# A change to a kernel

A Trainium2 kernel in raw Bass. Each change is traced through the code before it is run; then its result is given, and at the end why.

## The inputs

From the reference program:

~~~python
kernel_name = 'mk_flamingo_gated_d1_seqx_r4_2eb7bf'
~~~

The reference program's inputs, by name, type and shape:

~~~text
x: float32 [16, 256, 512]
ctx_2048: float32 [16, 256, 512]
g_xattn: float32 [1]
g_ffn: float32 [1]
L0_xattn_Wq: float32 [512, 2048]
L0_xattn_Wk: float32 [512, 2048]
L0_xattn_Wv: float32 [512, 2048]
L0_xattn_Wo: float32 [2048, 512]
L0_ffn_w_gate: float32 [2048, 512]
L0_ffn_w_up: float32 [2048, 512]
L0_ffn_w_down: float32 [512, 2048]
L0_ffn_ln_weight: float32 [2048]
~~~

## The kernel

This version passes the check below. Parts that the changes do not touch are left out, as marked.

~~~python
from contextlib import ExitStack
import numpy as np
import concourse.bass as bass
from concourse import mybir
F32 = mybir.dt.float32
F16 = mybir.dt.float16
BF16 = mybir.dt.bfloat16
I32 = mybir.dt.int32
U32 = mybir.dt.uint32
ALU = mybir.AluOpType
ACT = mybir.ActivationFunctionType
AX = mybir.AxisListType
ALL_MAX = bass.bass_isa.ReduceOp.max
ALL_ADD = bass.bass_isa.ReduceOp.add
P = 128
HI, LO = 0, 1
PAIRS = ((HI, HI), (HI, LO), (LO, HI))
LN_EPS, QUANT_EPS, RMS_EPS = 1e-5, 1e-5, 1e-6
QP = 127.0
MAGIC = 1.5 * 2.0 ** 23
EXP_BITS = 0x7F800000
# ... lines 22 to 29 stand in the diff
    HD = P
    NH = HD_ALL // HD
    NT = S // P
    KT = D // P
    Q = 4
    NQ = NH // Q
# ... lines 36 to 38 left out
    with ExitStack() as ctx:
        def sb(name, shape, dt):
            return ctx.enter_context(nc.sbuf_tensor(name, shape, dt))
        def sem(name):
            return ctx.enter_context(nc.semaphore(name))
        w_sb = {n: sb(f"w_{n}", [P, 2, KT * HD_ALL], F16) for n in "kqvo"}
        w_view = {n: w_sb[n][:, :, :].rearrange("p a (t n) -> p a t n", t=KT) for n in "kqv"}
        wo_view = w_sb["o"][:, :, :].rearrange("p a (h n) -> p a h n", h=NH)
        w_f32 = {n: w_sb[n][:, :, :].rearrange("p a n -> p (a n)").bitcast(F32) for n in "kqvo"}
# ... lines 48 to 54 stand in the diff
        resid = sb("resid", [P, NT, D], F32)
        split = sb("split", [P, NT, 2, D], F16)
        QK = sb("QK", [P, 2, 2, 2 * S], F16)
        Pf = sb("Pf", [P, 2, NT, S], F32)
# ... lines 59 to 64 stand in the diff
        wscl = sb("wscl", [P, 4], F32)
        gsb = sb("gsb", [P, 2], F32)
        kqk = sb("kqk", [P, 2], F32)
        cmax = sb("cmax", [P, 4], F32)
        bscl = sb("bscl", [P, 8], F32)
# ... lines 70 to 76 stand in the diff
        ssc = sb("ssc", [P, 2, NT], F32)
        rinv = sb("rinv", [P, 2, NT], F32)
        ps = [ctx.enter_context(nc.psum_tensor(f"ps{i}", [P, 512], F32)) for i in range(8)]
# ... lines 80 to 86 stand in the diff
        gate_in, gate_tanh, konst_a, konst_done = sem("gate_in"), sem("gate_tanh"), sem("konst_a"), sem("konst_done")
        ident_zero, ident_done, power_done = sem("ident_zero"), sem("ident_done"), sem("power_done")
        x_in, c_in, resid_in, x1_out = sem("x_in"), sem("c_in"), sem("resid_in"), sem("x1_out")
        bn_done, mv_done, veps_done, rstd_done, rs_done = (sem(n) for n in ("bn_done", "mv_done", "veps_done", "rstd_done", "rs_done"))
        xn_done, split_hi, split_lo = sem("xn_done"), sem("split_hi"), sem("split_lo")
        cmax_done, call_done, cclip_done, cexp_done, cscl_done = (sem(n) for n in ("cmax_done", "call_done", "cclip_done", "cexp_done", "cscl_done"))
        nscl_done, bscl_done, oscl_done = sem("nscl_done"), sem("bscl_done"), sem("oscl_done")
        turned, turned_out = sem("turned"), sem("turned_out")
        qk_done, qk_hi, qk_lo = sem("qk_done"), sem("qk_hi"), sem("qk_lo")
        v_done, v_hi, v_lo = sem("v_done"), sem("v_hi"), sem("v_lo")
        s_done, mx_done, nb_done, exp_done = sem("s_done"), sem("mx_done"), sem("nb_done"), sem("exp_done")
        ssc_done, rinv_done, p_hi, p_lo = sem("ssc_done"), sem("rinv_done"), sem("p_hi"), sem("p_lo")
        pt_done, pt_out, pv_done, o_hi, o_lo = (sem(n) for n in ("pt_done", "pt_out", "pv_done", "o_hi", "o_lo"))
        y_done, y_out = sem("y_done"), sem("y_out")
        dve_passed, pool_passed = sem("dve_passed"), sem("pool_passed")
        block = ctx.enter_context(nc.Block())
        x_tiles = x.rearrange("b (t p) d -> b p t d", p=P)
        c_tiles = ctxt.rearrange("b (t p) d -> b p t d", p=P)
# ... lines 105 to 113 stand in the diff
        def wait(e, s, v):
            if not isinstance(v, int) or v > 0:
                e.wait_ge(s, v)
        def run(e, head_step, finish):
            def quad(b, k, first_quad=False, last=False):
                for i in range(Q):
                    n = b * NH + k * Q + i
                    head_step(n, b, k, i, first_quad, (not last or first_is_zero(k)))
            def first_is_zero(k):
                return isinstance(k, int) and k == 0
# ... lines 124 to 133 stand in the diff
            finish()
        NALL = NB * NH
        def back(k, i, by):
            if isinstance(k, int) and k == 0:
                return (i - by) % NH
# ... lines 139 to 148 stand in the diff
                sp.dma_start(resid[:, :, :], x_tiles[b]).then_inc(resid_in, 16)
# ... lines 150 to 190 stand in the diff
            def ctxt_max(b):
# ... lines 192 to 209 stand in the diff
                for t in range(NT):
                    wait(act, xn_done, NT * b + t + 1)
                    wait(act, turned, 2 * NT * b - NT + t + 1)
                    nc.scalar.activation(split[:, t, HI, :], xraw[:, t, :], ACT.Copy).then_inc(split_hi, 1)
            def split_c(b):
                for t in range(NT):
                    wait(act, cscl_done, b + 1)
                    wait(act, turned, 2 * NT * b + t + 1)
                    nc.scalar.activation(split[:, t, HI, :], craw[:, t, :], ACT.Copy, scale=cmax[:, 3:4]).then_inc(split_hi, 1)
            def v_unit(u, group):
# ... lines 220 to 246 stand in the diff
                for t in range(NT):
                    last = nc.scalar.activation(Pf[:, i % 2, t, :], Sp[i % 2][:, t * S:(t + 1) * S], ACT.Exp,
                                                bias=nb_[:, i % 2, t:t + 1], scale=bscl[:, 0:1],
                                                accum_out=ssum[:, i % 2, t:t + 1])
                last.then_inc(exp_done, 1)
            def pt_copy(n):
                wait(act, pt_done, n + 1)
                wait(act, pv_done, n)
                nc.scalar.activation(PT[:, :, :, :].rearrange("p a t q -> p (a t q)"), PTp16[:, :], ACT.Copy).then_inc(pt_out, 1)
            def qk_high(n, i):
                wait(act, qk_done, n + 1)
                wait(act, s_done, n - 1)
                nc.scalar.activation(QK[:, i % 2, HI, :], QKp[i % 2][:, :], ACT.Copy, scale=PROJ_SCALE).then_inc(qk_hi, 1)
            def o_high(n, h):
                wait(act, pv_done, n + 1)
                nc.scalar.activation(OT[:, bass.ds(h, 1), HI, :].rearrange("p a q -> p (a q)"), Op[:, 0:S], ACT.Copy,
                                     scale=1.0 / PROB_SCALE).then_inc(o_hi, 1)
            def head_step(n, b, k, i, first_quad, with_v):
                live = lambda lag: not first_quad or i >= lag
                quad0 = isinstance(k, int)
                last_batch = isinstance(b, int) and b == NB - 1
                if i > 0:
                    qk_high(n - 1, i - 1)
# ... lines 270 to 289 stand in the diff
                    o_high(n - 4, NH - 4 + lag)
                    if lag < 2:
                        softmax(n - 2, n % 2)
                    if lag < 3:
# ... lines 294 to 296 left out
        def _(dve):
            def x_stats(b):
                wait(dve, x_in, 16 * (b + 1))
                for t in range(NT):
                    nc.vector.bn_stats(bn[:, t, :], xraw[:, t, :]).then_inc(bn_done, 1)
                for t in range(NT):
                    wait_apart(dve, bn_done, NT * b + t + 1, dve_passed)
                    nc.vector.bn_aggr(mv[:, t, :], bn[:, t, :]).then_inc(mv_done, 1)
                for t in range(NT):
                    wait(dve, mv_done, NT * b + t + 1)
                    nc.vector.tensor_scalar_add(mv[:, t, 1:2], mv[:, t, 1:2], LN_EPS).then_inc(veps_done, 1)
            def norm_x(b):
                for t in range(NT):
                    wait(dve, rstd_done, NT * b + t + 1)
                    nc.vector.tensor_scalar_mul(rstd[:, t, 1:2], rstd[:, t, 0:1], LN_SCALE).then_inc(rs_done, 1)
                for t in range(NT):
# ... lines 313 to 322 stand in the diff
                nc.vector.tensor_scalar(scl.bitcast(I32), exp2.bitcast(I32), -1.0, float((254 + TOP) << 23),
                                        ALU.mult, ALU.add).then_inc(s_done_, 1)
            def ctxt_max(b):
                wait(dve, c_in, 16 * (b + 1))
                nc.vector.tensor_reduce(cmax[:, 0:1], craw[:, :, :], AX.XY, ALU.max, apply_absolute_value=True).then_inc(cmax_done, 1)
            def ctxt_scale(b):
                power_of_two(cmax[:, 1:2], bscl[:, 6:7], cmax[:, 2:3], cmax[:, 3:4],
                             (call_done, cclip_done, cexp_done, cscl_done), b + 1)
            def next_scales(b):
                wait(dve, konst_done, 2)
                wait(dve, cexp_done, b + 1)
                wait(dve, bscl_done, 2 * b)
                nc.vector.tensor_scalar(bscl[:, 3:4], cmax[:, 2:3], kqk[:, 0:1], None, ALU.mult).then_inc(nscl_done, 1)
                nc.vector.tensor_scalar(bscl[:, 5:6], cmax[:, 2:3], kqk[:, 1:2], None, ALU.mult).then_inc(nscl_done, 1)
# ... lines 337 to 340 left out
            def split_c_low(b):
                for t in range(NT):
                    wait(dve, split_hi, 2 * NT * b + NT + t + 1)
                    nc.vector.scalar_tensor_tensor(split[:, t, LO, :], craw[:, t, :], cmax[:, 3:4], split[:, t, HI, :],
                                                   ALU.mult, ALU.subtract).then_inc(split_lo, 1)
            def turn_out(b, which):
                for t in range(NT):
                    wait(dve, turned, 2 * NT * b + which * NT + t + 1)
                    par = b % 2
                    dst = xcT[:, bass.ds(par, 1), which, :, :, t * P:(t + 1) * P].rearrange("p o a k q -> p (o a k) q")
                    nc.vector.tensor_copy(dst, MISC[t][:, :].bitcast(F16).rearrange("p (a q) -> p a q", q=P)).then_inc(turned_out, 1)
            def v_low(u, group):
# ... lines 353 to 389 stand in the diff
            norm_x(0)
            ctxt_scale(0)
# ... lines 392 to 408 stand in the diff
                wait(dve, mx_done, n + 1)
                nc.vector.tensor_scalar(nb_[:, i % 2, :], mx[:, i % 2, :], bscl[:, 1:2], None, ALU.mult).then_inc(nb_done, 1)
            def probabilities(n, i):
# ... lines 412 to 421 left out
                for t in range(NT):
                    last = nc.vector.scalar_tensor_tensor(Ps[:, i % 2, LO, t, :], Pf[:, i % 2, t, :], rinv[:, i % 2, t:t + 1],
                                                          Ps[:, i % 2, HI, t, :], ALU.mult, ALU.subtract)
                last.then_inc(p_lo, 1)
            def qk_low(n, i):
                wait(dve, qk_hi, n + 1)
                nc.vector.scalar_tensor_tensor(QK[:, i % 2, LO, :], QKp[i % 2][:, :], PROJ_SCALE, QK[:, i % 2, HI, :],
                                               ALU.mult, ALU.subtract).then_inc(qk_lo, 1)
            def o_low(n, h):
                wait(dve, o_hi, n + 1)
                at = lambda part: OT[:, bass.ds(h, 1), part, :].rearrange("p a q -> p (a q)")
                nc.vector.scalar_tensor_tensor(at(LO), Op[:, 0:S], 1.0 / PROB_SCALE, at(HI), ALU.mult, ALU.subtract).then_inc(o_lo, 1)
            def output(b):
                wait(dve, resid_in, 16 * (b + 1))
                for t in range(NT):
                    wait(dve, y_done, NT * b + t + 1)
                    nc.vector.scalar_tensor_tensor(resid[:, t, :], MISC[t][:, :], bscl[:, 2:3], resid[:, t, :],
                                                   ALU.mult, ALU.add).then_inc(y_out, 1)
# ... lines 440 to 445 stand in the diff
                if live(4):
                    o_low(n - 4, back(k, i, 4))
                if live(2):
                    probabilities(n - 2, i)
                if live(1):
                    if quad0 and i == 1:
# ... lines 452 to 482 stand in the diff
                    o_low(n - 4, NH - 4 + lag)
                    if lag < 2:
                        probabilities(n - 2, n % 2)
                    if lag < 1:
                        row_max(n - 1, (n - 1) % 2)
                output(NB - 1)
# ... lines 489 to 508 stand in the diff
                for kt in range(KT):
                    for pw, pm in PAIRS:
                        last = nc.tensor.matmul(
                            QKp[i % 2][:, side * S:(side + 1) * S],
                            w[:, pw, kt, bass.ds(h * P, P)],
                            xcT[:, bass.ds(par, 1), side, pm, kt, :].rearrange("p a q -> p (a q)"),
                            start=(kt == 0 and (pw, pm) == PAIRS[0]), stop=(kt == KT - 1 and (pw, pm) == PAIRS[-1]))
                return last
            def v_tiles(u, b, group, tenant):
# ... lines 518 to 536 left out
            def turn_probs(n, i):
                wait(pe, p_lo, n + 1)
                wait(pe, pt_out, n)
                for part in (HI, LO):
                    for kt in range(NT):
                        for t in range(NT):
                            at = (part * NT + kt) * S + t * P
                            last = nc.tensor.transpose(PTp16[:, at:at + P], Ps[:, i % 2, part, t, kt * P:(kt + 1) * P], ident[:, :])
                last.then_inc(pt_done, 1)
            def values(n, h):
                wait(pe, pt_out, n + 1)
                wait(pe, o_lo, n)
                for kt in range(NT):
                    for pv, pp in PAIRS:
                        last = nc.tensor.matmul(Op[:, 0:S], V[:, pv, kt, bass.ds(h * P, P)], PT[:, pp, kt, :],
# ... lines 552 to 558 stand in the diff
                    for h in range(NH):
                        for po, pw in PAIRS:
                            last = nc.tensor.matmul(MISC[t][:, :], OT[:, h, po, t * P:(t + 1) * P], wo_view[:, pw, h, :],
# ... lines 562 to 571 stand in the diff
                quad0 = isinstance(k, int)
                last_batch = isinstance(b, int) and b == NB - 1
# ... lines 574 to 601 stand in the diff
                    turn_probs(n - 3, (n - 3) % 2)
                    if lag < 1:
                        scores(n - 1, (n - 1) % 2)
                    values(n - 3, NH - 3 + lag)
                output(NB - 1, (v_lo, NT * (NB * NQ - 1)))
            run(pe, head_step, finish)
def feed_forward(nc, x1, gate, w_gate, w_up, w_down, ln_weight, out):
    T, D = x1.shape
    I = w_gate.shape[0]
    KD, KI = D // P, I // P
    TILES = T // P
    CH = 512
    NC = I // CH
    GROUP = 8
    XS = 6
    assert (KD, NC, KI) == (4, 4, 16) and TILES % 2 == 0
    with ExitStack() as ctx:
        def sb(name, shape, dt):
            return ctx.enter_context(nc.sbuf_tensor(name, shape, dt))
        def sem(name):
            return ctx.enter_context(nc.semaphore(name))
# ... lines 623 to 636 left out
        junk = sb("junk", [P, 2, CH], BF16)
        hq = sb("hq", [P, 2, I], BF16)
        hT = sb("hT", [P, KI, P], BF16)
        ident = sb("identb", [P, P], BF16)
        cst = sb("cst", [P, 3], F32)
        xdq = sb("xdq", [P, 2, 2], F32)
        gsb = sb("gsb2", [P, 2], F32)
# ... lines 644 to 652 left out
        wsum_done, wpart_done, wtot_done, wmean_done, winv_done, wdq_done = (sem(n) for n in (
# ... lines 654 to 661 left out
        h_turned, hT_done, y_done, y_out, stored = (sem(n) for n in ("h_turned", "hT_done", "fy_done", "fy_out", "stored"))
        block = ctx.enter_context(nc.Block())
        w_dram = [w_gate.rearrange("(t p) n -> p t n", p=P), w_up.rearrange("(t p) n -> p t n", p=P),
# ... lines 665 to 671 left out
        def wait(e, s, v):
            if not isinstance(v, int) or v > 0:
                e.wait_ge(s, v)
# ... lines 675 to 732 left out
                nc.gpsimd.tensor_tensor(xst[:, i, 8:9], xst[:, i, 15:16], cst[:, 1:2], ALU.pow).then_inc(xs_done["rstd"], 1)
# ... lines 734 to 741 left out
                nc.gpsimd.tensor_tensor(hst[:, i, 10:11], hst[:, i, 9:10], cst[:, 1:2], ALU.pow).then_inc(hs_done["rstd"], 1)
# ... lines 743 to 837 left out
        def _(dve):
            def weight_stats(j):
                dve.wait_ge(nat_in[j], 16)
                nc.vector.tensor_reduce(wsum[:, j, :], nat[:, j % 2, :].rearrange("p (a n) -> p a n", a=KI), AX.X, ALU.add,
                                        apply_absolute_value=True).then_inc(wsum_done, 1)
                dve.wait_ge(wsum_done, j + 1)
                nc.vector.tensor_reduce(wst[:, j, 0:1], wsum[:, j, :], AX.X, ALU.add).then_inc(wpart_done, 1)
            def weight_scale(j):
                dve.wait_ge(wtot_done, j + 1)
                nc.vector.tensor_scalar(wst[:, j, 2:3], wst[:, j, 1:2], 1.0 / (I * D), QUANT_EPS, ALU.mult, ALU.max).then_inc(wmean_done, 1)
                dve.wait_ge(wmean_done, j + 1)
                nc.vector.reciprocal(wst[:, j, 3:4], wst[:, j, 2:3]).then_inc(winv_done, 1)
                if j == 2:
                    dve.wait_ge(gate_tanh, 1)
                    nc.vector.tensor_scalar(wst[:, j, 4:5], wst[:, j, 2:3], gsb[:, 1:2], 1.0 / QP, ALU.mult, ALU.mult).then_inc(wdq_done, 1)
                else:
                    nc.vector.tensor_scalar_mul(wst[:, j, 4:5], wst[:, j, 2:3], 1.0 / QP).then_inc(wdq_done, 1)
# ... lines 855 to 865 left out
            def x_stats(t, i):
                S_ = xs_done
                col = lambda a: xst[:, i, a:a + 1]
                slot = x1t[:, bass.ds(t % XS, 1), :].rearrange("p a d -> p (a d)")
                wait(dve, x1_in, 16 * (t + 1))
                nc.vector.bn_stats(xst[:, i, 0:6], slot).then_inc(S_["bn"], 1)
# ... lines 872 to 893 left out
                nc.vector.tensor_scalar(col(12), col(11), col(8), QP, ALU.mult, ALU.mult).then_inc(S_["scale"], 1)
# ... lines 895 to 931 left out
                nc.vector.tensor_scalar(col(14), col(13), col(10), QP, ALU.mult, ALU.mult).then_inc(S_["scale"], 1)
# ... lines 933 to 1062 left out
def program(nc, x, ctxt, g_xattn, g_ffn, wq, wk, wv, wo, w_gate, w_up, w_down, ln_weight, out):
    NB, S, D = x.shape
# ... lines 1065 to 1082 left out
~~~

## The check

Each version is built for the chip and then run in the instruction-level simulator with its race detector on. The run must end, and the outputs must be finite and agree with the reference within bounds. A version can fail by a data race, a semaphore race, a deadlock, NaN or inf, wrong values, a read of memory that it has not written, or a refusal by the build. The simulator fills memory that was never written with NaN and refuses most reads of bytes that still belong to an earlier tile. The race detector takes semaphore waits and drains, with what follows from them, as order. Queue order serves between TensorE's matmuls and transposes, except in the row-tile case below; on another engine it does not order a compute instruction's write after an earlier compute instruction's read, whatever the distance. It also counts as data races, when nothing orders them, two engines on one PSUM bank and 32-partition quadrant, reads included; two matmuls from different row tiles of one tiling mode into one bank and quadrant; and two Pool instructions in which different Q7 cores both read or both write the same 16 partitions, the cores being counted from each operand's start partition. A wait on an engine's compute instruction covers its earlier compute instructions. Most reads of SBUF or PSUM bytes last written under another tensor's name are refused, padding included.

## Change 1, to the kernel above

~~~diff
--- before.py
+++ after.py
@@ -22,8 +22,10 @@
 TOP = 14
 LN_SCALE = 2.0 ** 11
 PROJ_SCALE = 2.0 ** -24
+V_SCALE = 2.0 ** -19
 PROB_SCALE = 2.0 ** 14
 TINY = 1e-30
+NORM_FLOOR = 2.0 ** -50
 def attention(nc, x, ctxt, gate, wq, wk, wv, wo, x1):
     NB, S, D = x.shape
     HD_ALL = wq.shape[1]
@@ -48,7 +50,7 @@
         VO = sb("VO", [P, 2, 2 * NT * HD_ALL], F16)
         V = VO[:, 0, :].rearrange("p (a t n) -> p a t n", a=2, t=NT)
         OT = VO[:, 1, :].rearrange("p (h a q) -> p h a q", h=NH, a=2)
-        vo_f32 = VO[:, :, :].rearrange("p a n -> p (a n)").bitcast(F32)
+        OT_f32 = VO[:, 1, :].bitcast(F32)
         xcT = sb("xcT", [P, 2, 2, 2, KT, S], F16)
         xraw = sb("xraw", [P, NT, D], F32)
         craw = sb("craw", [P, NT, D], F32)
@@ -59,6 +61,7 @@
         Ps = sb("Ps", [P, 2, 2, NT, S], F16)
         PT = sb("PT", [P, 2, NT, S], F16)
         ident = sb("ident", [P, P], F16)
+        wpart = sb("wpart", [P, 4, 4], F32)
         wmax = sb("wmax", [P, 4], F32)
         wall = sb("wall", [P, 4], F32)
         wexp = sb("wexp", [P, 4], F32)
@@ -70,7 +73,7 @@
         bn = sb("bn", [P, NT, 6], F32)
         mv = sb("mv", [P, NT, 2], F32)
         rstd = sb("rstd", [P, NT, 2], F32)
-        power = sb("power", [P, 1], F32)
+        power = sb("power", [P, 2], F32)
         mx = sb("mx", [P, 2, NT], F32)
         nb_ = sb("nb_", [P, 2, NT], F32)
         ssum = sb("ssum", [P, 2, NT], F32)
@@ -80,7 +83,8 @@
         QKp, Sp, PTp, Op, MISC = ps[0:2], ps[2:4], ps[4], ps[5], ps[6:8]
         PTp16 = PTp[:, :].bitcast(F16)
         w_in = {n: sem(f"w_in_{n}") for n in "kqvo"}
-        wo_half_in = sem("wo_half_in")
+        wpart_done, wsq_done, wtot_done = sem("wpart_done"), sem("wsq_done"), sem("wtot_done")
+        wo_scaled, wo_hi, wo_lo = sem("wo_scaled"), sem("wo_hi"), sem("wo_lo")
         wmax_done, wall_done, wscl_done = sem("wmax_done"), sem("wall_done"), sem("wscl_done")
         wclip_done, wexp_done = sem("wclip_done"), sem("wexp_done")
         whi_done, wlo_done = sem("whi_done"), sem("wlo_done")
@@ -105,9 +109,17 @@
         x1_tiles = x1.rearrange("b (t p) d -> b p t d", p=P)
         w_dram = {n: w.rearrange("(t p) n -> p t n", p=P) for n, w in (("k", wk), ("q", wq), ("v", wv))}
         wo_dram = wo.rearrange("(h p) n -> p h n", p=P)
-        w_stage = {"k": w_f32["o"], "v": w_f32["q"], "q": vo_f32, "o": w_f32["o"]}
-        ORDER = "kvqo"
-        HALF = NH // 2
+        ORDER = "vkqo"
+        CHUNKS, CW = 4, KT * 512
+        STAGE = {"v": "o", "k": "q", "q": "o"}
+        def staged(n, c):
+            return w_f32[STAGE[n]][:, c * CW:(c + 1) * CW].rearrange("p (t n) -> p t n", t=KT)
+        def split_of(n, part, c):
+            return w_view[n][:, part, :, c * 512:(c + 1) * 512]
+        def wo_slot(s):
+            return OT_f32[:, (s % 2) * CW:(s % 2 + 1) * CW]
+        def wo_split(part, c):
+            return w_sb["o"][:, part, c * CW:(c + 1) * CW]
         def wait_apart(e, s, v, passed):
             wait(e, s, v)
             e.sem_inc(passed, 1)
@@ -124,10 +136,13 @@
             quad(0, 0, first_quad=True)
             with e.Fori(1, NQ) as k:
                 quad(0, k)
-            with e.Fori(1, NB - 1) as b:
+            with e.Fori(1, NB - 2) as b:
                 quad(b, 0)
                 with e.Fori(1, NQ) as k:
                     quad(b, k)
+            quad(NB - 2, 0)
+            with e.Fori(1, NQ) as k:
+                quad(NB - 2, k)
             quad(NB - 1, 0, last=True)
             with e.Fori(1, NQ) as k:
                 quad(NB - 1, k, last=True)
@@ -139,10 +154,13 @@
             return k * Q + (i - by)
         @block.sync
         def _(sp):
-            def load_raw(b):
+            def load_x(b):
+                wait(sp, split_lo, 2 * NT * b - NT)
+                wait(sp, split_hi, 2 * NT * b - NT)
+                sp.dma_start(xraw[:, :, :], x_tiles[b]).then_inc(x_in, 16)
+            def load_c(b):
                 wait(sp, split_lo, 2 * NT * b)
                 wait(sp, split_hi, 2 * NT * b)
-                sp.dma_start(xraw[:, :, :], x_tiles[b]).then_inc(x_in, 16)
                 sp.dma_start(craw[:, :, :], c_tiles[b]).then_inc(c_in, 16)
             def load_resid(b):
                 wait(sp, x1_out, 16 * b)
@@ -150,41 +168,54 @@
             def store_x1(b):
                 wait(sp, y_out, NT * (b + 1))
                 sp.dma_start(x1_tiles[b], resid[:, :, :]).then_inc(x1_out, 16)
+            def load_weight(n):
+                for c in range(CHUNKS):
+                    if n == "q":
+                        sp.wait_ge(whi_done, c + 1)
+                        sp.wait_ge(wlo_done, c + 1)
+                    sp.dma_start(staged(n, c), w_dram[n][:, :, c * 512:(c + 1) * 512]).then_inc(w_in[n], 16)
+            load_x(0)
+            load_c(0)
             sp.dma_start(gsb[:, 0:1], gate.rearrange("(a n) -> a n", a=1).to_broadcast([P, 1])).then_inc(gate_in, 16)
-            load_raw(0)
-            for n in ORDER[:3]:
-                sp.dma_start(w_stage[n].rearrange("p (t n) -> p t n", t=KT), w_dram[n]).then_inc(w_in[n], 16)
-            load_resid(0)
-            sp.wait_ge(whi_done, 1)
-            sp.wait_ge(wlo_done, 1)
-            sp.dma_start(w_stage["o"].rearrange("p (h n) -> p h n", h=NH), wo_dram).then_inc(w_in["o"], 16)
-            for half in range(2):
-                sp.wait_ge(whi_done, 3 + half)
-                sp.wait_ge(wlo_done, 3 + half)
-                sp.wait_ge(wmax_done, 4)
-                sp.dma_start(vo_f32[:, 4096:8192].rearrange("p (h n) -> p h n", h=HALF),
-                             wo_dram[:, half * HALF:(half + 1) * HALF, :]).then_inc(wo_half_in, 16)
-            load_raw(1)
-            with sp.Fori(1, NB - 1) as b:
-                load_raw(b + 1)
+            for n in "vkq":
+                load_weight(n)
+            load_x(1)
+            for s in range(2 * CHUNKS):
+                if 2 <= s < 6:
+                    sp.wait_ge(wsq_done, CHUNKS + s - 1)
+                elif s >= 6:
+                    sp.wait_ge(wo_lo, s - 5)
+                c = s % CHUNKS
+                sp.dma_start(wo_slot(s).rearrange("p (h n) -> p h n", h=Q), wo_dram[:, c * Q:(c + 1) * Q, :]).then_inc(w_in["o"], 16)
+                if s == 3:
+                    load_c(1)
+                    load_resid(0)
+            load_x(2)
+            load_c(2)
+            with sp.Fori(1, NB - 2) as b:
+                load_x(b + 2)
+                load_c(b + 2)
                 store_x1(b - 1)
                 load_resid(b)
-            store_x1(NB - 2)
-            load_resid(NB - 1)
+            for b in (NB - 2, NB - 1):
+                store_x1(b - 1)
+                load_resid(b)
             store_x1(NB - 1)
             sp.wait_ge(x1_out, 16 * NB)
         @block.gpsimd
         def _(pool):
             nc.gpsimd.memset(ident[:, :], 0.0).then_inc(ident_zero, 1)
-            nc.gpsimd.memset(power[:, :], -0.5).then_inc(power_done, 1)
+            nc.gpsimd.memset(power[:, 0:1], -0.5).then_inc(power_done, 1)
+            nc.gpsimd.memset(power[:, 1:2], 0.5).then_inc(power_done, 1)
             pool.wait_ge(ident_zero, 1)
             nc.gpsimd.affine_select(out=ident[:, :], in_=ident[:, :], compare_op=ALU.not_equal, fill=1.0, base=0,
                                     pattern=[[-1, P]], channel_multiplier=1).then_inc(ident_done, 1)
-            pool.wait_ge(power_done, 1)
-            def normalise(b):
+            pool.wait_ge(power_done, 2)
+            def x_rstd(b):
                 for t in range(NT):
                     wait(pool, veps_done, NT * b + t + 1)
-                    nc.gpsimd.tensor_tensor(rstd[:, t, 0:1], mv[:, t, 1:2], power[:, :], ALU.pow).then_inc(rstd_done, 1)
+                    nc.gpsimd.tensor_tensor(rstd[:, t, 0:1], mv[:, t, 1:2], power[:, 0:1], ALU.pow).then_inc(rstd_done, 1)
+            def split_x_low(b):
                 for t in range(NT):
                     wait(pool, split_hi, 2 * NT * b + t + 1)
                     nc.gpsimd.tensor_tensor(split[:, t, LO, :], xraw[:, t, :], split[:, t, HI, :], ALU.subtract).then_inc(split_lo, 1)
@@ -192,18 +223,37 @@
                 wait(pool, cexp_done, b)
                 wait_apart(pool, cmax_done, b + 1, pool_passed)
                 nc.gpsimd.partition_all_reduce(cmax[:, 1:2], cmax[:, 0:1], P, ALL_MAX).then_inc(call_done, 1)
-            def weight_max(j):
+            def weight_bound(j):
                 pool.wait_ge(wmax_done, j + 1)
-                nc.gpsimd.partition_all_reduce(wall[:, j:j + 1], wmax[:, j:j + 1], P, ALL_MAX).then_inc(wall_done, 1)
+                if ORDER[j] in "kq":
+                    nc.gpsimd.partition_all_reduce(wall[:, j:j + 1], wmax[:, j:j + 1], P, ALL_MAX).then_inc(wall_done, 1)
+                else:
+                    nc.gpsimd.partition_all_reduce(wmax[:, j:j + 1], wmax[:, j:j + 1], P, ALL_ADD).then_inc(wtot_done, 1)
+                    pool.wait_ge(wtot_done, j // 3 + 1)
+                    nc.gpsimd.tensor_tensor(wall[:, j:j + 1], wmax[:, j:j + 1], power[:, 1:2], ALU.pow).then_inc(wall_done, 1)
+            def wo_low(c):
+                pool.wait_ge(wo_hi, c + 1)
+                nc.gpsimd.tensor_tensor(wo_split(LO, c), wo_slot(c), wo_split(HI, c), ALU.subtract).then_inc(wo_lo, 1)
+            def for_next(b, second):
+                split_x_low(b + 1)
+                ctxt_max(b + 1)
+                if second:
+                    x_rstd(b + 2)
             ctxt_max(0)
-            normalise(0)
+            x_rstd(0)
+            split_x_low(0)
             for j in range(4):
-                weight_max(j)
+                weight_bound(j)
+            x_rstd(1)
+            wo_low(0)
+            split_x_low(1)
+            for c in range(1, CHUNKS):
+                wo_low(c)
             ctxt_max(1)
-            normalise(1)
-            with pool.Fori(1, NB - 1) as b:
-                ctxt_max(b + 1)
-                normalise(b + 1)
+            x_rstd(2)
+            with pool.Fori(1, NB - 2) as b:
+                for_next(b, True)
+            for_next(NB - 2, False)
         @block.scalar
         def _(act):
             def split_x(b):
@@ -220,27 +270,44 @@
                 for t in range(NT):
                     wait(act, v_done, NT * u + t + 1)
                     nc.scalar.activation(V[:, HI, t, bass.ds(group * 512, 512)], MISC[t][:, :], ACT.Copy,
-                                         scale=PROJ_SCALE).then_inc(v_hi, 1)
-            def split_weight(j):
+                                         scale=V_SCALE).then_inc(v_hi, 1)
+            def weight_squares(j, c, junk, junk_free):
                 n = ORDER[j]
+                act.wait_ge(w_in[n], 16 * (c + 1))
+                if junk_free:
+                    act.wait_ge(wsq_done, junk_free)
+                src = wo_slot(c) if n == "o" else w_f32[STAGE[n]][:, c * CW:(c + 1) * CW]
+                nc.scalar.activation(junk, src, ACT.Square, accum_out=wpart[:, j, c:c + 1]).then_inc(wsq_done, 1)
+            def split_weight(j, c):
                 act.wait_ge(wscl_done, j + 1)
-                if n == "o":
-                    for half in range(2):
-                        act.wait_ge(wo_half_in, 16 * (half + 1))
-                        nc.scalar.activation(w_sb["o"][:, HI, half * 4096:(half + 1) * 4096], vo_f32[:, 4096:8192], ACT.Copy,
-                                             scale=wscl[:, j:j + 1]).then_inc(whi_done, 1)
-                else:
-                    if n == "q":
-                        act.wait_ge(wlo_done, 2)
-                    nc.scalar.activation(w_sb[n][:, HI, :], w_stage[n], ACT.Copy, scale=wscl[:, j:j + 1]).then_inc(whi_done, 1)
+                if j == 2:
+                    act.wait_ge(wlo_done, 2 * CHUNKS)
+                nc.scalar.activation(split_of(ORDER[j], HI, c), staged(ORDER[j], c), ACT.Copy, scale=wscl[:, j:j + 1]).then_inc(whi_done, 1)
+            def split_wo(c):
+                s = CHUNKS + c
+                act.wait_ge(w_in["o"], 16 * (s + 1))
+                act.wait_ge(wscl_done, 4)
+                nc.scalar.activation(wo_slot(s), wo_slot(s), ACT.Copy, scale=wscl[:, 3:4]).then_inc(wo_scaled, 1)
+                act.wait_ge(wo_scaled, c + 1)
+                act.wait_ge(wlo_done, 3 * CHUNKS)
+                nc.scalar.activation(wo_split(HI, c), wo_slot(s), ACT.Copy).then_inc(wo_hi, 1)
+            split_x(0)
+            weight_squares(0, 0, w_sb["v"][:, HI, 0:CW].bitcast(BF16), 0)
+            split_c(0)
+            for c in range(1, CHUNKS):
+                weight_squares(0, c, w_sb["v"][:, HI, c * CW:(c + 1) * CW].bitcast(BF16), 0)
             act.wait_ge(gate_in, 16)
             nc.scalar.activation(gsb[:, 1:2], gsb[:, 0:1], ACT.Tanh).then_inc(gate_tanh, 1)
-            split_x(0)
-            split_c(0)
-            for j in range(4):
-                split_weight(j)
+            for c in range(CHUNKS):
+                split_weight(0, c)
             for u in range(3):
                 v_unit(u, u)
+            for c in range(CHUNKS):
+                split_weight(1, c)
+            for c in range(CHUNKS):
+                weight_squares(3, c, Ps[:, :, :, :, :].rearrange("p b a t k -> p (b a t k)").bitcast(BF16), CHUNKS + c if c else 0)
+            for c in range(CHUNKS):
+                split_weight(2, c)
             def softmax(n, i):
                 wait(act, nb_done, n + 1)
                 wait(act, p_lo, n - 1)
@@ -270,20 +337,23 @@
                 if live(4):
                     if i == 0 and not quad0:
                         wait(act, y_done, NT * b)
+                        if isinstance(b, int) and b == 0:
+                            act.wait_ge(wo_lo, CHUNKS)
                     o_high(n - 4, back(k, i, 4))
                 if live(2):
                     softmax(n - 2, i % 2)
                 if live(3):
                     pt_copy(n - 3)
+                if quad0 and i == 3 and not last_batch:
+                    split_c(b + 1)
                 if i == 3:
                     qk_high(n, i)
                     if with_v:
                         v_unit(b * NQ + k + 3, 3 if quad0 else k - 1)
-                if quad0 and not last_batch:
-                    if i == 1:
-                        split_x(b + 1)
-                    if i == 2:
-                        split_c(b + 1)
+                if first_quad:
+                    split_wo(i)
+                if quad0 and i == 0 and not last_batch:
+                    split_x(b + 1)
             def finish():
                 for lag in range(LAG + 1):
                     n = NALL + lag
@@ -313,10 +383,10 @@
                     wait(dve, rs_done, NT * b + t + 1)
                     nc.vector.tensor_scalar(xraw[:, t, :], xraw[:, t, :], mv[:, t, 0:1], rstd[:, t, 1:2],
                                             ALU.subtract, ALU.mult).then_inc(xn_done, 1)
-            def power_of_two(src, clipped, exp2, scl, sems, count):
+            def power_of_two(src, clipped, exp2, scl, sems, count, floor=TINY):
                 all_done, clip_done, e_done, s_done_ = sems
                 wait(dve, all_done, count)
-                nc.vector.tensor_scalar_max(clipped, src, TINY).then_inc(clip_done, 1)
+                nc.vector.tensor_scalar_max(clipped, src, floor).then_inc(clip_done, 1)
                 wait(dve, clip_done, count)
                 nc.vector.tensor_scalar(exp2.bitcast(I32), clipped.bitcast(I32), EXP_BITS, None, ALU.bitwise_and).then_inc(e_done, 1)
                 wait(dve, e_done, count)
@@ -353,37 +423,37 @@
                 for t in range(NT):
                     wait(dve, v_hi, NT * u + t + 1)
                     cols = bass.ds(group * 512, 512)
-                    nc.vector.scalar_tensor_tensor(V[:, LO, t, cols], MISC[t][:, :], PROJ_SCALE, V[:, HI, t, cols],
+                    nc.vector.scalar_tensor_tensor(V[:, LO, t, cols], MISC[t][:, :], V_SCALE, V[:, HI, t, cols],
                                                    ALU.mult, ALU.subtract).then_inc(v_lo, 1)
-            def weight_max(j):
+            def weight_max(j, c):
                 n = ORDER[j]
-                dve.wait_ge(w_in[n], 16)
-                nc.vector.tensor_reduce(wmax[:, j:j + 1], w_stage[n], AX.X, ALU.max, apply_absolute_value=True).then_inc(wmax_done, 1)
+                dve.wait_ge(w_in[n], 16 * (c + 1))
+                nc.vector.tensor_reduce(wpart[:, j, c:c + 1], w_f32[STAGE[n]][:, c * CW:(c + 1) * CW], AX.X, ALU.max,
+                                        apply_absolute_value=True).then_inc(wpart_done, 1)
             def weight_scale(j):
+                by_max = ORDER[j] in "kq"
+                if by_max:
+                    dve.wait_ge(wpart_done, j * CHUNKS)
+                else:
+                    dve.wait_ge(wsq_done, (j // 3 + 1) * CHUNKS)
+                nc.vector.tensor_reduce(wmax[:, j:j + 1], wpart[:, j, :], AX.X, ALU.max if by_max else ALU.add).then_inc(wmax_done, 1)
                 power_of_two(wall[:, j:j + 1], bscl[:, 7:8], wexp[:, j:j + 1], wscl[:, j:j + 1],
-                             (wall_done, wclip_done, wexp_done, wscl_done), j + 1)
-            def split_weight_low(j):
+                             (wall_done, wclip_done, wexp_done, wscl_done), j + 1, TINY if by_max else NORM_FLOOR)
+            def split_weight_low(j, c):
                 n = ORDER[j]
-                if n == "o":
-                    for half in range(2):
-                        dve.wait_ge(whi_done, j + half + 1)
-                        cols = slice(half * 4096, (half + 1) * 4096)
-                        nc.vector.scalar_tensor_tensor(w_sb["o"][:, LO, cols], vo_f32[:, 4096:8192], wscl[:, j:j + 1],
-                                                       w_sb["o"][:, HI, cols], ALU.mult, ALU.subtract).then_inc(wlo_done, 1)
-                else:
-                    dve.wait_ge(whi_done, j + 1)
-                    nc.vector.scalar_tensor_tensor(w_sb[n][:, LO, :], w_stage[n], wscl[:, j:j + 1], w_sb[n][:, HI, :],
-                                                   ALU.mult, ALU.subtract).then_inc(wlo_done, 1)
+                dve.wait_ge(whi_done, CHUNKS * j + c + 1)
+                nc.vector.scalar_tensor_tensor(split_of(n, LO, c), staged(n, c), wscl[:, j:j + 1], split_of(n, HI, c),
+                                               ALU.mult, ALU.subtract).then_inc(wlo_done, 1)
             def constants():
                 dve.wait_ge(wexp_done, 4)
-                ik, iv, iq, io = range(4)
+                ik, iv, iq, io = (ORDER.index(n) for n in "kvqo")
                 nc.vector.tensor_scalar(kqk[:, 0:1], wexp[:, iq:iq + 1], wexp[:, ik:ik + 1], None, ALU.mult).then_inc(konst_a, 1)
                 nc.vector.tensor_scalar(kqk[:, 1:2], wexp[:, iv:iv + 1], wexp[:, io:io + 1], None, ALU.mult).then_inc(konst_a, 1)
                 dve.wait_ge(konst_a, 2)
                 dve.wait_ge(gate_tanh, 1)
                 nc.vector.tensor_scalar_mul(kqk[:, 0:1], kqk[:, 0:1],
                                             SCALE * 2.0 ** (-3 * TOP) / LN_SCALE / PROJ_SCALE ** 2).then_inc(konst_done, 1)
-                nc.vector.tensor_scalar(kqk[:, 1:2], kqk[:, 1:2], gsb[:, 1:2], 2.0 ** (-3 * TOP) / PROJ_SCALE,
+                nc.vector.tensor_scalar(kqk[:, 1:2], kqk[:, 1:2], gsb[:, 1:2], 2.0 ** (-3 * TOP) / V_SCALE,
                                         ALU.mult, ALU.mult).then_inc(konst_done, 1)
             ctxt_max(0)
             x_stats(0)
@@ -392,17 +462,21 @@
             turn_out(0, 0)
             split_c_low(0)
             turn_out(0, 1)
-            for j in range(3):
-                weight_max(j)
-                weight_scale(j)
-                split_weight_low(j)
-            weight_max(3)
-            weight_scale(3)
-            constants()
-            next_scales(0)
-            split_weight_low(3)
-            for u in range(3):
-                v_low(u, u)
+            weight_scale(0)
+            for c in range(CHUNKS):
+                split_weight_low(0, c)
+            v_low(0, 0)
+            for c in range(CHUNKS):
+                weight_max(1, c)
+            weight_scale(1)
+            v_low(1, 1)
+            for c in range(CHUNKS):
+                weight_max(2, c)
+            weight_scale(2)
+            v_low(2, 2)
+            for c in range(CHUNKS):
+                split_weight_low(1, c)
+            split_weight_low(2, 0)
             def row_max(n, i):
                 wait(dve, s_done, n + 1)
                 nc.vector.tensor_reduce(mx[:, i % 2, :], Sp[i % 2][:, :].rearrange("p (t k) -> p t k", t=NT), AX.X, ALU.max).then_inc(mx_done, 1)
@@ -440,6 +514,7 @@
             def head_step(n, b, k, i, first_quad, with_v):
                 live = lambda lag: not first_quad or i >= lag
                 quad0 = isinstance(k, int)
+                second = not (isinstance(b, int) and b >= NB - 2)
                 last_batch = isinstance(b, int) and b == NB - 1
                 if i > 0:
                     qk_low(n - 1, i - 1)
@@ -452,31 +527,38 @@
                         take_score_scale(b)
                         dve.wait_ge(bscl_done, 2 * b + 2)
                     row_max(n - 1, (i - 1) % 2)
+                if first_quad:
+                    if i == 0:
+                        weight_scale(3)
+                        constants()
+                        next_scales(0)
+                        x_stats(1)
+                        norm_x(1)
+                    if i < 3:
+                        split_weight_low(2, i + 1)
+                if quad0 and i == 2 and not last_batch:
+                    turn_out(b + 1, 0)
+                if quad0 and i == 3:
+                    if not last_batch:
+                        ctxt_max(b + 1)
+                        if second:
+                            x_stats(b + 2)
+                        ctxt_scale(b + 1)
+                        split_c_low(b + 1)
+                        if second:
+                            norm_x(b + 2)
+                    if not first_quad:
+                        output(b - 1)
+                    wait(dve, y_out, NT * b)
+                    nc.vector.tensor_copy(bscl[:, 2:3], bscl[:, 5:6]).then_inc(oscl_done, 1)
+                    if not last_batch:
+                        wait(dve, oscl_done, b + 1)
+                        next_scales(b + 1)
+                        turn_out(b + 1, 1)
                 if i == 3:
                     qk_low(n, i)
-                if i == 3:
-                    if quad0:
-                        if not first_quad:
-                            output(b - 1)
-                        wait(dve, y_out, NT * b)
-                        nc.vector.tensor_copy(bscl[:, 2:3], bscl[:, 5:6]).then_inc(oscl_done, 1)
-                        if not last_batch:
-                            wait(dve, oscl_done, b + 1)
-                            next_scales(b + 1)
                     if with_v:
                         v_low(b * NQ + k + 3, 3 if quad0 else k - 1)
-                if quad0 and not last_batch:
-                    if i == 0:
-                        ctxt_max(b + 1)
-                        x_stats(b + 1)
-                    if i == 1:
-                        norm_x(b + 1)
-                        ctxt_scale(b + 1)
-                    if i == 2:
-                        turn_out(b + 1, 0)
-                        split_c_low(b + 1)
-                    if i == 3:
-                        turn_out(b + 1, 1)
             def finish():
                 for lag in range(LAG + 1):
                     n = NALL + lag
@@ -489,20 +571,16 @@
             run(dve, head_step, finish)
         @block.tensor
         def _(pe):
-            def turn(b, which, ahead=False):
-                for t in range(NT):
-                    wait(pe, split_lo, 2 * NT * b + which * NT + t + 1)
-                    wait(pe, split_hi, 2 * NT * b + which * NT + t + 1)
-                    if not ahead:
-                        wait(pe, v_lo, NT * ((b - 1) * NQ + 2 + which) + t + 1)
-                    elif which == 1:
-                        wait(pe, turned_out, 2 * NT * b + t + 1)
-                    out = MISC[t][:, :].bitcast(F16)
-                    for part in (HI, LO):
-                        for kt in range(KT):
-                            last = nc.tensor.transpose(out[:, (part * KT + kt) * P:(part * KT + kt + 1) * P],
-                                                       split[:, t, part, kt * P:(kt + 1) * P], ident[:, :])
-                    last.then_inc(turned, 1)
+            def turn(b, which, t, tenant):
+                wait(pe, split_lo, 2 * NT * b + which * NT + t + 1)
+                wait(pe, split_hi, 2 * NT * b + which * NT + t + 1)
+                wait(pe, tenant[0], tenant[1] + t + 1)
+                out = MISC[t][:, :].bitcast(F16)
+                for part in (HI, LO):
+                    for kt in range(KT):
+                        last = nc.tensor.transpose(out[:, (part * KT + kt) * P:(part * KT + kt + 1) * P],
+                                                   split[:, t, part, kt * P:(kt + 1) * P], ident[:, :])
+                last.then_inc(turned, 1)
             def project(n, b, h, i, side):
                 w = w_view["qk"[side]]
                 par = b % 2
@@ -552,7 +630,7 @@
                                                 start=(kt == 0 and (pv, pp) == PAIRS[0]), stop=(kt == NT - 1 and (pv, pp) == PAIRS[-1]))
                 last.then_inc(pv_done, 1)
             def output(b, tenant):
-                pe.wait_ge(wlo_done, 5)
+                pe.wait_ge(wo_lo, CHUNKS)
                 wait(pe, o_lo, NH * (b + 1))
                 for t in range(NT):
                     wait(pe, tenant[0], tenant[1] + t + 1)
@@ -562,10 +640,12 @@
                                                     start=(h == 0 and (po, pw) == PAIRS[0]), stop=(h == NH - 1 and (po, pw) == PAIRS[-1]))
                     last.then_inc(y_done, 1)
             pe.wait_ge(ident_done, 1)
-            turn(0, 0, ahead=True)
-            turn(0, 1, ahead=True)
-            pe.wait_ge(wlo_done, 3)
+            for t in range(NT):
+                turn(0, 0, t, (split_lo, 0))
+            for t in range(NT):
+                turn(0, 1, t, (turned_out, 0))
             for u in range(3):
+                pe.wait_ge(wlo_done, u + 1)
                 v_tiles(u, 0, u, (turned_out, NT) if u == 0 else (v_lo, NT * (u - 1)))
             def head_step(n, b, k, i, first_quad, with_v):
                 live = lambda lag: not first_quad or i >= lag
@@ -574,28 +654,37 @@
                 h = k * Q + i
                 if quad0 and i == 0:
                     wait(pe, turned_out, 2 * NT * (b + 1))
+                if isinstance(b, int) and b == 0 and i == 0:
+                    pe.wait_ge(wlo_done, 2 * CHUNKS + (1 if first_quad else CHUNKS))
                 wait(pe, qk_lo, n - 1)
                 project(n, b, h, i, 0)
                 if live(3):
                     turn_probs(n - 3, (i + 1) % 2)
                 if live(1):
                     scores(n - 1, (i + 1) % 2)
-                project(n, b, h, i, 1).then_inc(qk_done, 1)
-                if quad0 and i == 2 and not last_batch:
-                    turn(b + 1, 0)
-                if i == 3:
+                if quad0 and i == 3:
+                    if not first_quad:
+                        output(b - 1, (v_lo, NT * (b * NQ + 2)) if last_batch else (turned_out, 2 * NT * (b + 1)))
+                    tenant = (turned_out, 2 * NT) if first_quad else (y_out, NT * (b - 1))
+                    if not last_batch:
+                        turn(b + 1, 1, 0, tenant)
+                    project(n, b, h, i, 1).then_inc(qk_done, 1)
+                    if not last_batch:
+                        turn(b + 1, 1, 1, tenant)
+                else:
+                    project(n, b, h, i, 1).then_inc(qk_done, 1)
+                if live(3):
+                    values(n - 3, back(k, i, 3))
+                if quad0 and i == 1 and not last_batch:
+                    for t in range(NT):
+                        turn(b + 1, 0, t, (v_lo, NT * (b * NQ + 2)))
+                if i == 3 and with_v:
+                    u = b * NQ + k + 3
                     if quad0:
-                        if not first_quad:
-                            output(b - 1, (v_lo, NT * (b * NQ + 2)) if last_batch else (turned_out, 2 * NT * (b + 1)))
-                        v_tiles(b * NQ + k + 3, b, 3, (turned_out, 2 * NT) if first_quad else (y_out, NT * (b - 1)))
-                        if not last_batch:
-                            turn(b + 1, 1)
-                    elif with_v:
-                        u = b * NQ + k + 3
+                        v_tiles(u, b, 3, tenant if last_batch else (turned_out, 2 * NT * (b + 1) + NT))
+                    else:
                         wait(pe, turned_out, 2 * NT * (b + 2))
                         v_tiles(u, b + 1, k - 1, (v_lo, NT * (u - 1)))
-                if live(3):
-                    values(n - 3, back(k, i, 3))
             def finish():
                 for lag in range(LAG):
                     n = NALL + lag
~~~

### Trace

1. Inventory, in diff order.
- Constants: V_SCALE 2^-19, NORM_FLOOR 2^-50.
- `OT_f32` replaces `vo_f32`. New `wpart`; `power` becomes [P, 2].
- New semaphores: `wpart_done`, `wsq_done`, `wtot_done`, `wo_scaled`, `wo_hi`, `wo_lo`.
- Weight order is "vkqo" in four chunks, staged v->o, k->q, q->o. wo passes through two slots in OT.
- `run` peels batch NB-2.
- SP: chunked loads; x and c loads are separate. Pool: norm through `pow`, wo low halves.
- ACT: squares, chunked splits, `split_wo(i)` in the first quad, moved `split_x` and `split_c`.
- DVE: chunked maxima and low splits, with part of them inside the first quad.
- PE: `turn` per t with tenant; `values`, `output` and projection reordered.

2. Sizes. S = 256 gives NT = 2, D = 512 gives KT = 4, and HD_ALL = 2048 gives NH = 16. `w_sb` holds 2*8192 fp16, which is 8192 fp32, so four chunks of CW = 2048 fit. `VO[:, 1, :]` is 8192 fp16, or 4096 fp32, which is two slots. The `Ps` junk view is 2*2*2*256 = 2048 elements. All views match.

3. Do the stages overlap live data? q's load into o waits `whi_done, c + 1` and `wlo_done, c + 1`, the v chunk splits; v's squares come earlier on ACT. `split_weight(2, ...)` overwrites w_sb["q"] and waits `wlo_done, 2 * CHUNKS`, after k's last low split. The v junk in w_sb["v"] HI precedes `split_weight(0, c)`, which waits `wscl_done`, itself behind `wsq_done` 4. These orders hold.

4. Scale chain. `weight_scale(0)` waits `wsq_done` 4; j=1 and j=2 wait `wpart_done` 4 and 8; j=3 waits `wsq_done` 8. Pool's `wtot_done` wait is `j // 3 + 1`: 1 for j=0, 2 for j=3. `power[:, 1:2]` is written by a memset and `power_done` 2 is waited. The V_SCALE change is undone in `kqk[:, 1:2]` by `/ V_SCALE`. For j=0 the exponent is read from a norm that is at least the maximum, so fp16 does not overflow. Values agree.

5. wo loads. s=0 and s=1 go out freely; s=2..5 wait `wsq_done` 5, 6, 7, 8; s=6 and s=7 wait `wo_lo` 1 and 2. Slot s%2 was last read by square s-2, or by the low split of c = s-6. The slot reuse is covered.

6. Do chunk loads sharing one semaphore matter? `load_weight("v")` issues four DMAs that each add 16 to `w_in["v"]`, with no wait between them. ACT then waits 16, 32, 48, 64. The Trainium skill's page "DMA: Bandwidth & Descriptors" says that with two DMAs in flight on one semaphore a partial threshold can pass before the earlier data has landed. That is a possible semaphore race. Whether the detector treats DMAs of one queue as ordered is not shown, so this remains a risk.

7. Does `split_wo(i)` in the first quad progress? Its waits are `w_in["o"]` 16*(s+1), `wscl_done` 4, `wo_scaled` c+1 and then
`act.wait_ge(wlo_done, 3 * CHUNKS)`, which is 12. It is called by `if first_quad: split_wo(i)`, so first with i=0.

8. Who raises `wlo_done` to 12? Only DVE's `split_weight_low`. Before the head loop DVE runs (0, 0..3) for 4, (1, 0..3) for 8 and (2, 0) for 9. In the first quad `if i < 3: split_weight_low(2, i + 1)` gives 10 at i=0, 11 at i=1 and 12 at i=2. ACT at i=0 therefore needs DVE to reach the end of its step i=2.

9. Can DVE get there while ACT stands in step i=0? DVE's step i=1 begins `if i > 0: qk_low(n - 1, i - 1)`, and `qk_low(0, 0)` has `wait(dve, qk_hi, n + 1)`, which is `qk_hi` >= 1. `split_weight_low(2, 2)` stands after it in the same step. `qk_hi` is raised only by ACT's `qk_high`.

10. Where does ACT issue `qk_high(0, 0)`? At `if i > 0: qk_high(n - 1, i - 1)`, the start of step i=1, which follows `split_wo(0)` in step i=0. The other call, `if i == 3: qk_high(n, i)`, is later still. Nothing before the head loop on ACT raises `qk_hi`; the preamble ends with `split_weight(2, c)`. The cycle is:
- ACT in step 0 waits `wlo_done` >= 12, which stands at 10.
- DVE in step 1 waits `qk_hi` >= 1, which stands at 0.
Both engines take their streams in program order, so neither reaches the instruction that the other needs.

11. Could an earlier wait stop things before this point, or another engine release them? `split_wo(0)` needs s=4 loaded. That load waits `wsq_done` 7, reached in the ACT preamble. `load_c(1)` after s=3 waits `split_lo` and `split_hi` 2*NT = 4, counts that batch 0 reaches. `load_resid(0)` needs nothing. `wscl_done` 4 comes from DVE at i=0, fed by `weight_bound(3)`. DVE's `norm_x(1)` needs Pool's `x_rstd(1)`, which stands before `wo_low(0)`. So DVE finishes step 0 and reaches `qk_low(0, 0)`. Pool stops at `wo_low(0)` on `wo_hi` 1, SP at s=6 on `wo_lo` 1. PE meets `wlo_done` 9 and projects head 0, raising `qk_done`, but ACT never comes to read it. None of them touches `wlo_done` or `qk_hi`.

12. Remaining places. The PE wait `2 * CHUNKS + CHUNKS` after the first quad would be met only after DVE step 2. `o_high` is guarded by `wo_lo` 4. `turn(b + 1, 1, 0, tenant)` in the first quad takes `turned_out` 4 + t + 1, which only comes from DVE's `turn_out(1, 0)`. These matter only after the point of the stop.

13. Weighing. The ACT and DVE cycle in the first quad is certain on every schedule, for it depends only on program order and on counts of 10 against 12 and 0 against 1. The shared DMA semaphore of step 6 would be met earlier, but depends on how the detector orders one queue. The forecast is a deadlock, with the semaphore race as the alternative.

Verdict before the run: it deadlocks (chance of passing: 3 in 100).

### Result

The version failed with a semaphore race.

~~~text
SemaphoreRace: Activation (I-261) waits for semaphore $102 w_in_v >= 16, which can be met by SP (I-55) (incremented it to 16) and also by SP (I-58) (incremented it to 64): on hardware the wait may pass after either.
~~~

## Trying a fix

Step 6 found it: `w_in_v` counts four chunk loads in flight. Activation's first wait, 16, can be met by SP's I-55, taking the count to 16, or I-58, taking it to 64. `k`, `q` and `wo` share the slip. Each load in flight needs its own semaphore.

~~~diff
--- before.py
+++ after.py
@@ -83,5 +83,5 @@
         QKp, Sp, PTp, Op, MISC = ps[0:2], ps[2:4], ps[4], ps[5], ps[6:8]
         PTp16 = PTp[:, :].bitcast(F16)
-        w_in = {n: sem(f"w_in_{n}") for n in "kqvo"}
+        w_in = {n: [sem(f"w_in_{n}{c}") for c in range(2 if n == "o" else 4)] for n in "kqvo"}
         wpart_done, wsq_done, wtot_done = sem("wpart_done"), sem("wsq_done"), sem("wtot_done")
         wo_scaled, wo_hi, wo_lo = sem("wo_scaled"), sem("wo_hi"), sem("wo_lo")
@@ -174,5 +174,5 @@
                         sp.wait_ge(whi_done, c + 1)
                         sp.wait_ge(wlo_done, c + 1)
-                    sp.dma_start(staged(n, c), w_dram[n][:, :, c * 512:(c + 1) * 512]).then_inc(w_in[n], 16)
+                    sp.dma_start(staged(n, c), w_dram[n][:, :, c * 512:(c + 1) * 512]).then_inc(w_in[n][c], 16)
             load_x(0)
             load_c(0)
@@ -187,5 +187,5 @@
                     sp.wait_ge(wo_lo, s - 5)
                 c = s % CHUNKS
-                sp.dma_start(wo_slot(s).rearrange("p (h n) -> p h n", h=Q), wo_dram[:, c * Q:(c + 1) * Q, :]).then_inc(w_in["o"], 16)
+                sp.dma_start(wo_slot(s).rearrange("p (h n) -> p h n", h=Q), wo_dram[:, c * Q:(c + 1) * Q, :]).then_inc(w_in["o"][s % 2], 16)
                 if s == 3:
                     load_c(1)
@@ -234,4 +234,5 @@
             def wo_low(c):
                 pool.wait_ge(wo_hi, c + 1)
+                pool.wait_ge(wlo_done, 2 * CHUNKS + CHUNKS // 2 + c // 2 + 1)
                 nc.gpsimd.tensor_tensor(wo_split(LO, c), wo_slot(c), wo_split(HI, c), ALU.subtract).then_inc(wo_lo, 1)
             def for_next(b, second):
@@ -274,5 +275,8 @@
             def weight_squares(j, c, junk, junk_free):
                 n = ORDER[j]
-                act.wait_ge(w_in[n], 16 * (c + 1))
+                if n == "o":
+                    act.wait_ge(w_in[n][c % 2], 16 * (c // 2 + 1))
+                else:
+                    act.wait_ge(w_in[n][c], 16)
                 if junk_free:
                     act.wait_ge(wsq_done, junk_free)
@@ -286,9 +290,9 @@
             def split_wo(c):
                 s = CHUNKS + c
-                act.wait_ge(w_in["o"], 16 * (s + 1))
+                act.wait_ge(w_in["o"][s % 2], 16 * (s // 2 + 1))
                 act.wait_ge(wscl_done, 4)
                 nc.scalar.activation(wo_slot(s), wo_slot(s), ACT.Copy, scale=wscl[:, 3:4]).then_inc(wo_scaled, 1)
                 act.wait_ge(wo_scaled, c + 1)
-                act.wait_ge(wlo_done, 3 * CHUNKS)
+                act.wait_ge(wlo_done, 2 * CHUNKS + c // 2 + 1)
                 nc.scalar.activation(wo_split(HI, c), wo_slot(s), ACT.Copy).then_inc(wo_hi, 1)
             split_x(0)
@@ -345,4 +349,6 @@
                 if live(3):
                     pt_copy(n - 3)
+                if first_quad:
+                    split_wo(i)
                 if quad0 and i == 3 and not last_batch:
                     split_c(b + 1)
@@ -351,6 +357,4 @@
                     if with_v:
                         v_unit(b * NQ + k + 3, 3 if quad0 else k - 1)
-                if first_quad:
-                    split_wo(i)
                 if quad0 and i == 0 and not last_batch:
                     split_x(b + 1)
@@ -428,5 +432,5 @@
             def weight_max(j, c):
                 n = ORDER[j]
-                dve.wait_ge(w_in[n], 16 * (c + 1))
+                dve.wait_ge(w_in[n][c], 16)
                 nc.vector.tensor_reduce(wpart[:, j, c:c + 1], w_f32[STAGE[n]][:, c * CW:(c + 1) * CW], AX.X, ALU.max,
                                         apply_absolute_value=True).then_inc(wpart_done, 1)
~~~

Chunk semaphores, and one per `wo` slot reissued only after its wait, close the race. The deadlock of steps 8 to 10 would follow, so `split_wo` and `wo_low` wait only for the `q` chunk they overwrite: 9 to 10 and 11 to 12. `split_wo(3)` must also precede `split_c(1)`, whose scale needs Pool's `ctxt_max(1)` behind `wo_low(3)`. Left-out lines and semaphore numbers remain risks, but no further cycle appears in the printed code. Chance of passing: 77 in 100.

The patched version passed the check.

The run confirms the patch as a whole: the chunk semaphores cure the race. The finer `wlo_done` waits and the moved `split_wo` were not run alone, and no chip ran it. The patch keeps the change's chunks and costs ten more semaphores. "Each load in flight needs its own semaphore" is stricter than the rule: loads in flight may share one if the only wait on it is for their full sum.

## Why change 1 failed

For a wait for at least a count of DMA increments, an uncounted one that is not ordered before the wait is safe only when ordered after the wait or after the counted increments; a later chunk's was neither. The Trainium skill's "DMA: Bandwidth & Descriptors" gives the reason: a DMA's 16 sums per-engine completions, which are not FIFO.

A chip could be harmed too: ACT could square stale bytes of the chunk, giving a wrong norm and scale. In the passing kernel each weight's `w_in` took one DMA, and the second `wo_half_in` load waited on splits of the first.

The trace in hindsight. Step 6 reached the real cause, then left it as a risk: "Whether the detector treats DMAs of one queue as ordered is not shown". The check's own text takes semaphore waits and drains, with what follows from them, as order, and the message shows that sharing SP's queue did not order these loads' increments. Step 13 ranked the race below the deadlock, although its wait is ACT's first weight wait, well before the head loop.

The deadlock of steps 7 to 10 recounts correctly from the code, but the race ended the check first, so no run showed it. Step 12 missed a further cycle in the first quad: ACT's `split_c(1)` stood before `split_wo(3)`, while its scale needed Pool's `ctxt_max(1)`, which stands after `wo_low(3)`. The patched version orders both cycles away.

To carry over. When several DMAs raise one semaphore, as the chunks of a load do here, check each wait for less than their full sum. It is a race unless every increment that it does not count is ordered before the wait, after the wait or after the increments that it counts.
